# Softmax row sums moved to the score banks, first shared-expert product started earlier, and routing work reordered between the shared-expert steps

A Trainium2 kernel in raw Bass, reviewed for correctness before it was run.

## The reference

~~~python
import numpy as np
import jax
import jax.numpy as jnp
def _softmax(x, axis=-1):
    return jax.nn.softmax(x, axis=axis)
def _gelu(x):
    return jax.nn.gelu(x, approximate=True)
def _silu(x):
    return jax.nn.silu(x)
def _sigmoid(x):
    return jax.nn.sigmoid(x)
def _layernorm(x, axis=-1, eps=1e-05):
    m = jnp.mean(x, axis=axis, keepdims=True)
    v = jnp.var(x, axis=axis, keepdims=True)
    return (x - m) / jnp.sqrt(v + eps)
def _scatter_add(tgt, idx, src, axis=0):
    return tgt.at[idx].add(src)
def _segment_sum(src, seg, n):
    return jax.ops.segment_sum(src, seg, n)
kernel_name = 'mk_adaln_d1_jaxref_r8_e04ca5'
def setup_inputs(seed: int=0):
    np.random.seed(seed)
    _w = jnp.asarray
    def _L0_attn_setup():
        import jax, jax.numpy as jnp
        import numpy as np
        DIM = 256
        HEADS = 32
        WINDOW = 8
        B = 4
        N = 197
        def _local_mask(w, n):
            i = jnp.arange(n)[:, None]
            j = jnp.arange(n)[None, :]
            d = jnp.abs(i - j).astype(jnp.float32)
            in_win = (j >= i - w) & (j < i + w)
            return jnp.where(in_win, (w - d / 2.0) / w, 0.0)
        key = jax.random.key(seed)
        k1, k2, k3, k4 = jax.random.split(key, 4)
        x = jax.random.normal(k1, (B, N, DIM), dtype=jnp.float32)
        qkv_w = jax.random.normal(k2, (3 * DIM, DIM), dtype=jnp.float32) * 0.02
        proj_w = jax.random.normal(k3, (DIM, DIM), dtype=jnp.float32) * 0.02
        proj_b = jax.random.normal(k4, (DIM,), dtype=jnp.float32) * 0.02
        return {'x': x, 'qkv_w': qkv_w, 'proj_w': proj_w, 'proj_b': proj_b}
    _L0_attn_in = _L0_attn_setup()
    def _L0_ffn_setup():
        import jax, jax.numpy as jnp
        import numpy as np
        TOPK = 2
        def _mlp(x, w1, w2, w3):
            a = jnp.dot(x, w1.T).astype(jnp.float32)
            b = jnp.dot(x, w3.T).astype(jnp.float32)
            h = (jax.nn.silu(a) * b).astype(x.dtype)
            return jnp.dot(h, w2.T)
        key = jax.random.key(seed)
        ks = jax.random.split(key, 8)
        B, S, D, I, E = (4, 256, 256, 176, 16)
        SI = I * 2
        sc = 0.02
        return {'x': jax.random.normal(ks[0], (B, S, D), jnp.bfloat16), 'gate_w': jax.random.normal(ks[1], (E, D), jnp.float32) * sc, 'w1': jax.random.normal(ks[2], (E, I, D), jnp.bfloat16) * sc, 'w2': jax.random.normal(ks[3], (E, D, I), jnp.bfloat16) * sc, 'w3': jax.random.normal(ks[4], (E, I, D), jnp.bfloat16) * sc, 'sw1': jax.random.normal(ks[5], (SI, D), jnp.bfloat16) * sc, 'sw2': jax.random.normal(ks[6], (D, SI), jnp.bfloat16) * sc, 'sw3': jax.random.normal(ks[7], (SI, D), jnp.bfloat16) * sc}
    _L0_ffn_in = _L0_ffn_setup()
    _L0_c = _w((lambda *s: np.random.randn(*s).astype(np.float32) * 0.05)(8, 256))
    _L0_wmod = _w((lambda *s: np.random.randn(*s).astype(np.float32) * 0.05)(256, 6 * 256) * 256 ** (-0.5))
    _d = {'L0_attn_x': _L0_attn_in['x'], 'L0_attn_qkv_w': _L0_attn_in['qkv_w'], 'L0_attn_proj_w': _L0_attn_in['proj_w'], 'L0_attn_proj_b': _L0_attn_in['proj_b'], 'L0_ffn_gate_w': _L0_ffn_in['gate_w'], 'L0_ffn_w1': _L0_ffn_in['w1'], 'L0_ffn_w2': _L0_ffn_in['w2'], 'L0_ffn_w3': _L0_ffn_in['w3'], 'L0_ffn_sw1': _L0_ffn_in['sw1'], 'L0_ffn_sw2': _L0_ffn_in['sw2'], 'L0_ffn_sw3': _L0_ffn_in['sw3'], 'L0_c': _L0_c, 'L0_wmod': _L0_wmod}
    _x0 = _d['L0_attn_x']
    _d['L0_attn_x'] = jax.random.normal(jax.random.fold_in(jax.random.key(seed), 1), (8, 256, 256), dtype=_x0.dtype)
    del _x0
    return _d
def reference(L0_attn_x, L0_attn_qkv_w, L0_attn_proj_w, L0_attn_proj_b, L0_ffn_gate_w, L0_ffn_w1, L0_ffn_w2, L0_ffn_w3, L0_ffn_sw1, L0_ffn_sw2, L0_ffn_sw3, L0_c, L0_wmod):
    def _L0_attn_ref(x, qkv_w, proj_w, proj_b):
        import jax, jax.numpy as jnp
        import numpy as np
        DIM = 256
        HEADS = 32
        WINDOW = 8
        B = 4
        N = 197
        def _local_mask(w, n):
            i = jnp.arange(n)[:, None]
            j = jnp.arange(n)[None, :]
            d = jnp.abs(i - j).astype(jnp.float32)
            in_win = (j >= i - w) & (j < i + w)
            return jnp.where(in_win, (w - d / 2.0) / w, 0.0)
        Bb, Nn, C = x.shape
        H = HEADS
        hd = C // H
        scale = hd ** (-0.5)
        qkv = (x @ qkv_w.T).reshape(Bb, Nn, 3, H, hd).transpose(2, 0, 3, 1, 4)
        q, k, v = (qkv[0], qkv[1], qkv[2])
        attn = jnp.einsum('bhnd,bhmd->bhnm', q, k) * scale
        m = _local_mask(WINDOW, Nn)
        attn = jnp.where(m != 0.0, attn * m, -jnp.inf)
        attn = jax.nn.softmax(attn, axis=-1)
        out = jnp.einsum('bhnm,bhmd->bhnd', attn, v)
        out = out.transpose(0, 2, 1, 3).reshape(Bb, Nn, C)
        return out @ proj_w.T + proj_b
    def _L0_ffn_ref(x, gate_w, w1, w2, w3, sw1, sw2, sw3):
        import jax, jax.numpy as jnp
        import numpy as np
        TOPK = 2
        def _mlp(x, w1, w2, w3):
            a = jnp.dot(x, w1.T).astype(jnp.float32)
            b = jnp.dot(x, w3.T).astype(jnp.float32)
            h = (jax.nn.silu(a) * b).astype(x.dtype)
            return jnp.dot(h, w2.T)
        B, S, D = x.shape
        E = gate_w.shape[0]
        xf = x.reshape(-1, D)
        T = xf.shape[0]
        scores = jax.nn.sigmoid(jnp.dot(xf.astype(jnp.float32), gate_w.T))
        topv, topi = jax.lax.top_k(scores, TOPK)
        topv = topv / topv.sum(axis=-1, keepdims=True)
        dw = jnp.zeros((T, E), jnp.float32).at[jnp.arange(T)[:, None], topi].add(topv)
        y0 = _mlp(xf, sw1, sw2, sw3).astype(jnp.float32)
        def step(y, ws):
            e1, e2, e3, we = ws
            out = _mlp(xf, e1, e2, e3).astype(jnp.float32)
            return (y + out * we[:, None], None)
        y, _ = jax.lax.scan(step, y0, (w1, w2, w3, dw.T))
        return y.astype(x.dtype).reshape(B, S, D)
    x = L0_attn_x
    mod = (_silu(L0_c) @ L0_wmod).reshape(L0_c.shape[0], 6, 1, -1)
    sa, ca, ga, sb, cb, gb = (mod[:, 0], mod[:, 1], mod[:, 2], mod[:, 3], mod[:, 4], mod[:, 5])
    ga = (2 * (ga >= 0) - 1) * jnp.maximum(jnp.abs(ga), 0.25)
    gb = (2 * (gb >= 0) - 1) * jnp.maximum(jnp.abs(gb), 0.25)
    h = _layernorm(x, axis=-1) * (1 + ca) + sa
    x = x + ga * _L0_attn_ref(h, L0_attn_qkv_w, L0_attn_proj_w, L0_attn_proj_b)
    h = _layernorm(x, axis=-1) * (1 + cb) + sb
    x = x + gb * _L0_ffn_ref(h, L0_ffn_gate_w, L0_ffn_w1, L0_ffn_w2, L0_ffn_w3, L0_ffn_sw1, L0_ffn_sw2, L0_ffn_sw3)
    return x
_drawn_inputs = setup_inputs
def setup_inputs(seed=0):
    import zlib
    import numpy as np
    out = dict(_drawn_inputs(seed))
    spreads = {}
    factors = {'L0_attn_qkv_w': 8.0,
     'L0_attn_proj_w': 8.0,
     'L0_attn_proj_b': 8.0,
     'L0_ffn_gate_w': 8.0,
     'L0_ffn_w1': 8.0,
     'L0_ffn_w2': 8.0,
     'L0_ffn_w3': 8.0,
     'L0_ffn_sw1': 8.0,
     'L0_ffn_sw2': 8.0,
     'L0_ffn_sw3': 8.0,
     'L0_c': 5.675,
     'L0_wmod': 5.654}
    for name, (base, spread) in spreads.items():
        noise = np.random.default_rng([zlib.crc32(name.encode()), seed]).standard_normal(out[name].shape)
        drawn = base * np.exp(spread * noise) if base else spread * noise
        out[name] = jnp.asarray(drawn.astype(out[name].dtype))
    for name, factor in factors.items():
        out[name] = (out[name] * factor).astype(out[name].dtype)
    return out
~~~

## The kernel before

This version passed the check below.

Parts that the change does not touch are left out, as marked.

~~~python
from contextlib import ExitStack
import concourse.bass as bass
import numpy as np
from concourse import mybir
F32 = mybir.dt.float32
I32 = mybir.dt.int32
BF16 = mybir.dt.bfloat16
ALU = mybir.AluOpType
ACT = mybir.ActivationFunctionType
AX = mybir.AxisListType
B, N, D = 8, 256, 256
T = B * N
P = 128
C = D // P
TT = T // P
U = N // P
HEADS, HD, WIN = 32, 8, 8
QB = 16
KB = 2 * QB
GH = 8
OC = GH * HD
G = D // OC
BL = P // QB
NBLK = G * GH
PADN = WIN + N + WIN
EPS = 1e-5
E, I, SI, TOPK = 16, 176, 352, 2
IH = I // 2
SK = -(-SI // P)
PARTS = 3
PB = 32 * PARTS
NS = (T * TOPK + E * (P - 1)) // P
RING = 4
GT = 4
GROUPS = TT // GT
STAGE = 2 * C * 6 * D
REST = C * E * SI - STAGE
ROUND = (0, TT - 3 * U, TT)
ROUNDS = len(ROUND) - 1
MOST = max(z - a for a, z in zip(ROUND, ROUND[1:]))
ZEROED = 6
AHEAD = 2
NONE = 8192
FC = {}
# ... lines 45 to 49 left out
FCW = _w
BCW = P + U * BL * QB + 2 * P
def build(nc, x, wqkvT, projT, proj_b, cT, wmod, gateT, w13T, w2T, sw13T, sw2T, cf, cb, out):
    ctx = ExitStack()
    with ctx:
        def sb(name, shape, dt=F32):
            return ctx.enter_context(nc.sbuf_tensor(name, shape, dt))
        def sem(name):
            return ctx.enter_context(nc.semaphore(name))
# ... lines 59 to 109 left out
        region = sb("region", [P, 12288])
        at = C * GH * N
        qbd = region[:, 0:at].rearrange("p (c h n) -> p c h n", c=C, h=GH)
        kT = attn.take("c n", (C, PADN,))
        qT = attn.take("c n", (C, N,))
        vS = attn.take("u d", (U, D,))
        S = region[:, at:at + 2048].rearrange("p (u h q) -> p u h q", u=U, h=GH)
        PT = region[:, at + 2048:at + 4096].rearrange("p (u h q) -> p u h q", u=U, h=GH)
        vbd = region[:, at + 4096:at + 8192].rearrange("p (b o f) -> p b o f", o=G, f=OC)
        vbd_h = region[:, at + 4096:at + 8192].rearrange("p (b m h) -> p b m h", m=KB, h=GH)
        mx = sb("mx", [P, U, NBLK])
        rsum = attn.take("u c t", (U, C, P,))
        w13 = region[:, 0:C * E * SI].rearrange("p (c e i) -> p c e i", c=C, e=E)
        yk = region[:, 0:TOPK * TT * D].rearrange("p (k t d) -> p k t d", k=TOPK, t=TT)
        w2 = sb("w2", [IH, 2, E, D])
        OT = attn.take("u c t", (U, C, P,))
# ... lines 126 to 129 left out
        zeros = sb("zeros", [P, D])
        sw13 = sb("sw13", [P, C, 2 * SI])
        sw2 = sb("sw2", [P, SK, D])
        score = sb("score", [P, TT, E])
        cand = sb("cand", [P, MOST, E])
# ... lines 135 to 147 left out
        posf = sb("posf", [P, 2, TOPK * TT])
        act_g = late.take("j t", (2, GT * P,))
        hid_g = late.take("j f t", (2, SK, GT * P,))
        yg = late.take("j d", (2, D,))
        lane_oh = [xT[:, k, 0:T // 2].bitcast(BF16).rearrange("p (t l) -> p t l", l=P) for k in range(TOPK)]
        tile_oh = late.take("k s", (TOPK * TT, NS,), BF16)
        val = late.take("k v s", (TOPK * TT, 2, NS,), BF16)
# ... lines 155 to 162 left out
        hT2 = last.take("j k t", (2, 2, P,))
        yo = last.take("j d", (RING, D,))
        ident = cft[:, FC["ident"][0]:FC["ident"][1]]
        window = cft[:, FC["window"][0]:FC["window"][1]]
        octets = cft[:, FC["octets"][0]:FC["octets"][1]]
        nhalf = cft[:, FC["nhalf"][0]:FC["nhalf"][1]]
        rev, lane, tileno, turn, row1, one = (cft[:, FC[n][0]:FC[n][1]] for n in (
            "rev", "lane", "tile", "turn", "row1", "one"))
        identb = cbt[:, 0:P]
        before = cbt[:, BCW - 2 * P:BCW - P]
        onesb = cbt[:, BCW - P:BCW]
        addmask = cbt[:, P:P + U * BL * QB].rearrange("p (u b t) -> p u b t", u=U, t=QB)
        bank = [ctx.enter_context(nc.psum_tensor(f"bank{i}", [P, 1024], F32)) for i in range(4)]
        SP = [bank[0], bank[1]]
        ZP = [bank[2][:, u * 512:u * 512 + D].rearrange("p (c t) -> p c t", c=C) for u in range(U)]
        SM = [bank[2][:, u * 512 + D:u * 512 + 2 * D].rearrange("p (c t) -> p c t", c=C) for u in range(U)]
        M0 = bank[3][:, 0:512]
        M1 = bank[3][:, 512:1024]
        M = [M0, M1]
        MB = [M[u][:, 0:C * P].rearrange("p (c t) -> p c t", c=C) for u in range(U)]
        LG = M1[:, C * P:C * P + U * E].rearrange("p (u e) -> p u e", u=U)
        def SA(n):
            return bank[n % 2][:, 0:GT * P]
        def SB(n):
            return bank[n % 2][:, 512:512 + GT * P]
        UPS = 3
        def UP(s):
            k = s % UPS
            return bank[k // 2][:, (k % 2) * 512:(k % 2) * 512 + 2 * I]
        RTP = bank[1][:, 512:512 + C * P]
        def HT(s):
            return bank[2][0:IH, (s % 2) * 512:(s % 2) * 512 + 2 * P].rearrange("p (k t) -> p k t", t=P)
        def YP(s):
            return bank[3][:, (s % 2) * 512:(s % 2) * 512 + D]
        ranks = M0[:, C * P:C * P + (MOST + 1) * E]
        sitting = bank[2][:, 512:512 + 2 * NS]
        vd = nc.dram_tensor("vd", [2, PADN, D], F32, kind="Internal").ap()
        moddram = nc.dram_tensor("moddram", [B, 6 * D], F32, kind="Internal").ap()
        hslots = nc.dram_tensor("hslots", [NS * P, D], F32, kind="Internal").ap()
        hslots_t = hslots.rearrange("(s p) d -> p s d", p=P)
        yrows = nc.dram_tensor("yrows", [TOPK * T, D], F32, kind="Internal").ap()
        l2_st, l2_mv, l2_ve, l2_rs, l2_xn, l2_mu, l2_h = (sem("l2_" + n) for n in (
            "st", "mv", "ve", "rs", "xn", "mu", "h"))
        xT_p, xT_s, lg_p, lg_s = (sem(n) for n in ("xT_p", "xT_s", "lg_p", "lg_s"))
        ld_g, ld_sw, ld_w2, ld_ew, w_s = (sem(n) for n in ("ld_g", "ld_sw", "ld_w2", "ld_ew", "w_s"))
        su_p, su_s, su_m, sy_p, sy_s, sh_s = (sem("s" + n) for n in ("u_p", "u_s", "u_m", "y_p", "y_s", "h_s"))
        rt, ohb_s, rank_p, rank_s, pos_s, gate_s, row_w = (sem(n) for n in (
            "rt", "ohb_s", "rank_p", "rank_s", "pos_s", "gate_s", "row_w"))
        row_z = sem("row_z")
        val_s, slot_p, who_s, exp_s = (sem(n) for n in ("val_s", "slot_p", "who_s", "exp_s"))
        up_p, silu_s, hid_s, ht_p, ht_s, y_p = (sem("m_" + n) for n in ("up", "silu", "hid", "ht", "hts", "y"))
        ld_pb = sem("ld_pb")
        rT_p, rT_s, yo_s = (sem(n) for n in ("rT_p", "rT_s", "yo_s"))
        fetch = [sem(f"fetch{k}") for k in range(RING)]
        put = [sem(f"put{k}") for k in range(RING)]
        ld_y = [sem(f"ld_y{k}") for k in range(B)]
        f_a, f_b, f_c, f_d = (sem("f_" + n) for n in "abcd")
        ld_c, ld_w = (sem("ld_" + n) for n in ("c", "w"))
        ld_x = [sem(f"ld_x{k}") for k in range(B)]
        ld_wm = [sem(f"ld_wm{k}") for k in range(3)]
        mod_c = sem("mod_c")
        c_exp, c_den, c_inv, c_silu = (sem("c_" + n) for n in ("exp", "den", "inv", "silu"))
        mod_p, mod_r, g_sgn, g_abs, g_fin, modT_p, modT_s, mod_st, mod_ld, ld_gb = (sem(n) for n in (
            "mod_p", "mod_r", "g_sgn", "g_abs", "g_fin", "modT_p", "modT_s", "mod_st", "mod_ld", "ld_gb"))
        pads, v_z, q_e, v_w, v_e, pb_s = (sem(n) for n in ("pads", "v_z", "q_e", "v_w", "v_e", "pb_s"))
        ln_st, ln_mv, ln_ve, ln_rs, ln_xn = (sem("ln_" + n) for n in ("st", "mv", "ve", "rs", "xn"))
        hT_p, hT_s, q_p, q_s, k_p, k_s, v_p, v_s = (sem(n) for n in (
            "hT_p", "hT_s", "q_p", "q_s", "k_p", "k_s", "v_p", "v_s"))
        s_p, s_m, st_p, s_mx, s_sub = (sem("s_" + n) for n in ("p", "m", "t", "mx", "sub"))
        pt_p, pt_s, z_p, z_r, o_s, pr_p, ga_s, x1_s = (sem(n) for n in (
            "pt_p", "pt_s", "z_p", "z_r", "o_s", "pr_p", "ga_s", "x1_s"))
        st_out = sem("st_out")
        block = ctx.enter_context(nc.Block())
        def wait(eng, s, v):
            if not (isinstance(v, int) and v <= 0):
                eng.wait_ge(s, v)
        def over(main):
            for it in range(B):
                main(it, it == 0, min(2, B - 1 - it))
        x_t = x.rearrange("(t p) d -> p t d", p=P)
        @block.sync
        def _(sp):
            sp.dma_start(cts[:, :, :], cT.rearrange("(c p) b -> p c b", p=P)).then_inc(ld_c, 16)
            wmod_t = wmod.rearrange("(c p) n -> p c n", p=P)
            def load_wmod(k):
                sp.dma_start(wms[:, :, k * 512:(k + 1) * 512], wmod_t[:, :, k * 512:(k + 1) * 512]).then_inc(ld_wm[k], 16)
# ... lines 249 to 259 left out
            def spread_q(b):
                wait(sp, q_s, b + 1)
                wait(sp, s_p, U * b)
                for h in range(GH):
                    sp.dma_start(qbd[h:P:GH, :, h, :], qT[h:P:GH, :, :]).then_inc(q_e, 16)
            def values_out(b):
                wait(sp, v_s, b + 1)
                wait(sp, v_e, 16 * G * (b - 1))
                sp.dma_start(vd[b % 2, WIN:WIN + N].rearrange("(u p) d -> p u d", p=P), vS[:, :, :]).then_inc(v_w, 16)
            def values_in(b):
                wait(sp, v_w, 16 * (b + 1))
                wait(sp, z_p, U * b)
                for o in range(G):
                    rows = vd[b % 2, :, OC * o:OC * (o + 1)]
                    sp.dma_start(vbd[KB * o:KB * (o + 1), :, o, :],
                                 bass.AP(rows.tensor, rows.offset, [[D, KB], [QB * D, N // QB], [1, OC]])).then_inc(v_e, 16)
            def modulation(b):
                wait(sp, l2_h, b - 1)
# ... lines 278 to 299 left out
            def load_rows(s):
                if s == 0:
                    sp.wait_ge(row_w, 16 * TOPK * TT)
                if s == 0:
                    sp.wait_ge(su_m, SK * AHEAD)
                wait(sp, rT_p, s - RING + 1)
                sp.dma_start(rows[:, s % RING, :], hslots[P * s:P * s + P]).then_inc(fetch[s % RING], 16)
# ... lines 307 to 321 left out
        def _(gp):
# ... lines 323 to 335 left out
            def load_shared():
                gp.dma_start(sw13[:, :, :], sw13T).then_inc(ld_sw, 16)
                gp.dma_start(sw2[:, :, :], sw2T).then_inc(ld_sw, 16)
            def load_second(k):
                for e in range(0, E, E // 2):
# ... lines 341 to 356 left out
            def place_rows(r, i):
                if i == 0:
                    gp.wait_ge(pos_s, r + 1)
                k, t = divmod(i, ROUND[r + 1] - ROUND[r])
                t += ROUND[r]
                gp.indirect_dma_start(hslots, bass.IndirectOffsetOnAxis(ap=posi[:, 0, k * TT + t:k * TT + t + 1], axis=0),
                                      hx[:, t, :], None).then_inc(row_w, 16)
            def main(it, first, after):
                if not first:
                    modulated(it - 1)
                if after > 1:
                    rstd1(it + 2)
                if it == 0:
                    load_shared()
                elif it < 3:
                    load_second(it - 1)
                if after == 0:
                    gp.wait_ge(row_z, 16 * ZEROED)
                    for i in range(FIRST):
                        place_rows(0, i)
                rstd2(it)
            FIRST = 4
            rstd1(0)
            rstd1(1)
            over(main)
            for i in range(FIRST, TOPK * ROUND[1]):
                place_rows(0, i)
            for i in range(TOPK * (ROUND[2] - ROUND[1])):
                place_rows(1, i)
            def give(s):
                if s == 0:
                    gp.wait_ge(who_s, 2)
                wait(gp, yo_s, s + 1)
                gp.indirect_dma_start(yrows, bass.IndirectOffsetOnAxis(ap=sloti[:, s:s + 1], axis=0),
                                      yo[:, s % RING, :], None, bounds_check=TOPK * T - 1,
                                      oob_is_err=False).then_inc(put[s % RING], 16)
            for s in range(NS):
# ... lines 394 to 400 left out
        def _(act):
# ... lines 402 to 419 left out
            def keep_q(b):
                wait(act, q_p, b + 1)
                wait(act, q_e, 16 * GH * b)
                act.activation(qT[:, :, :].rearrange("p c n -> p (c n)"), M1, ACT.Copy).then_inc(q_s, 1)
            def keep_k(b):
# ... lines 425 to 433 left out
            def turned_h(b):
# ... lines 435 to 437 left out
                for u in range(U):
                    t = U * b + u
                    last = act.activation(xT[:, :, t * P:(t + 1) * P], MB[u], ACT.Copy)
                last.then_inc(xT_s, 1)
            def gate_exp(b):
                wait(act, lg_p, b + 1)
                act.activation(score[:, U * b:U * b + U, :], LG, ACT.Exp, scale=-1.0).then_inc(lg_s, 1)
            def exponent(it, u):
                n = U * it + u
                wait(act, pt_p, n + 1)
                wait(act, z_p, n - U + 1)
                act.activation(PT[:, u].rearrange("p h q -> p (h q)"), SP[u][:, :], ACT.Exp).then_inc(pt_s, 1)
            def main(it, first, after):
                if after:
                    scaled_h(it + 1)
                    keep_q(it + 1)
                exponent(it, 0)
                if after:
                    keep_k(it + 1)
                exponent(it, 1)
                if after:
                    keep_v(it + 1)
                if not first:
# ... lines 461 to 475 left out
            def silu_g(n):
                p = SI - (SK - 1) * P if n % SK == SK - 1 else P
                wait(act, su_p, n + 1)
                wait(act, su_m, n - 1)
                act.activation(act_g[0:p, n % 2, :], SA(n)[0:p], ACT.Silu).then_inc(su_s, 1)
            w13f = region[:, 0:C * E * SI]
            def widen(at, n, k, of):
# ... lines 483 to 489 left out
            silu_g(2)
            act.wait_ge(z_p, TT)
            act.wait_ge(ld_ew, 16)
            for n in range(3, SK * AHEAD):
# ... lines 494 to 521 left out
            def scaled_y(b):
# ... lines 523 to 528 left out
                last.then_inc(f_a, 1)
            for n in range(SK * AHEAD, SK * GROUPS):
                silu_g(n)
                if n >= SK * AHEAD + 2:
                    scaled_y(n - SK * AHEAD - 2)
            for b in range(SK * (GROUPS - AHEAD) - 2, B):
                scaled_y(b)
        @block.vector
        def _(dve):
# ... lines 538 to 563 left out
            dve.wait_ge(mod_p, 1)
            dve.tensor_copy(modrow[:, 0:D], bank[0][0:B, 0:D])
            dve.tensor_scalar(modrow[:, D:2 * D], bank[0][0:B, D:2 * D], 1.0, None, ALU.add).then_inc(mod_c, 1)
            ln1_stats(0)
            ln1_apply(0)
# ... lines 569 to 572 left out
            dve.wait_ge(mod_p, 3)
            dve.tensor_copy(modrow[:, 2 * D:4 * D], bank[0][0:B, 512:1024])
            dve.tensor_scalar(modrow[:, 4 * D:5 * D], bank[1][0:B, 0:D], 1.0, None, ALU.add)
            dve.tensor_copy(modrow[:, 5 * D:6 * D], bank[1][0:B, D:2 * D]).then_inc(mod_r, 1)
            dve.wait_ge(mod_r, 1)
            for i, k in enumerate((2, 5)):
                g = modrow[:, k * D:(k + 1) * D]
                dve.tensor_scalar(gtmp[:, i], g, 0.0, 2.0, ALU.is_ge, ALU.mult)
# ... lines 581 to 585 left out
            dve.wait_ge(g_abs, 1)
            for i, k in enumerate((2, 5)):
                last = dve.tensor_tensor(modrow[:, k * D:(k + 1) * D], gtmp[:, i], gtmp[:, 2 + i], ALU.mult)
            last.then_inc(g_fin, 1)
            def by_window(it, u):
                n = U * it + u
                wait(dve, s_p, n + 1)
                wait(dve, pt_p, n - U + 1)
                dve.tensor_tensor(S[:, u].rearrange("p h (b t) -> p h b t", t=QB),
                                  SP[u][:, :].rearrange("p (b h t) -> p h b t", b=BL, h=GH),
                                  window.unsqueeze(1).unsqueeze(1).to_broadcast([P, GH, BL, QB]), ALU.mult).then_inc(s_m, 1)
            def less_maximum(it, u):
                n = U * it + u
                wait(dve, st_p, n + 1)
                sv = SP[u][:, :].rearrange("p (k j) -> p k j", j=KB)
                dve.tensor_reduce(mx[:, u], sv, AX.X, ALU.max).then_inc(s_mx, 1)
                wait(dve, s_mx, n + 1)
                dve.tensor_tensor(S[:, u].rearrange("p h (o j) -> p (h o) j", j=KB), sv,
                                  mx[:, u, :].unsqueeze(2).to_broadcast([P, NBLK, KB]), ALU.subtract).then_inc(s_sub, 1)
            def over_sum(it, u):
                n = U * it + u
                wait(dve, z_p, n + 1)
                dve.reciprocal(rsum[:, u], SM[u]).then_inc(z_r, 1)
                wait(dve, z_r, n + 1)
                wait(dve, pr_p, n - U + 1)
                dve.tensor_tensor(OT[:, u], ZP[u], rsum[:, u], ALU.mult).then_inc(o_s, 1)
            def residual(it, u):
                n = U * it + u
                wait(dve, pr_p, n + 1)
                wait(dve, mod_ld, 16 * (it + 1))
                dve.tensor_tensor(ao[:, u], SP[u][:, 512:512 + D], modb[:, it % 2, 0:D], ALU.mult).then_inc(ga_s, 1)
                wait(dve, ga_s, n + 1)
                dve.tensor_tensor(xs[:, n, :], xs[:, n, :], ao[:, u], ALU.add).then_inc(x1_s, 1)
            def ln2_stats(it):
                wait(dve, x1_s, U * it + U)
                for u in range(U):
                    last = dve.bn_stats(bst2[:, u], xs[:, U * it + u, :])
                last.then_inc(l2_st, 1)
                wait(dve, l2_st, it + 1)
                for u in range(U):
# ... lines 626 to 678 left out
            def placed(r):
# ... lines 680 to 693 left out
                link(dve.tensor_tensor(last_shift, last_shift, keep, ALU.subtract))
            def main(it, first, after):
                if after == 0:
                    ranked(0)
# ... lines 698 to 718 left out
                over_sum(it, 1)
                if after:
                    by_window(it + 1, 0)
                residual(it, 1)
# ... lines 723 to 748 left out
            TK = TOPK * TT
            def gates():
                link(dve.tensor_tensor(den[:, :], top[:, 0], top[:, 1], ALU.add))
                link(dve.reciprocal(den[:, :], den[:, :]))
                dve.tensor_tensor(gatew[:, :, :], top[:, :, :], den[:, :].unsqueeze(1).to_broadcast([P, TOPK, TT]),
                                  ALU.mult).then_inc(gate_s, 1)
            def owners(r):
                link(dve.tensor_tensor(owner[:, :, :], tileno.unsqueeze(2).to_broadcast([P, NS, E]),
                                       behind[:, r + 1].unsqueeze(1).to_broadcast([P, NS, E]), ALU.is_ge))
# ... lines 758 to 767 left out
            def lane_onehot(k):
                wait(dve, su_p, SK * AHEAD)
                dve.tensor_tensor(lane_oh[k], lane.unsqueeze(1).to_broadcast([P, TT, P]),
                                  posf[:, 0, k * TT:(k + 1) * TT].unsqueeze(2).to_broadcast([P, TT, P]), ALU.is_equal)
            def tile_onehot():
                link(dve.tensor_tensor(tile_oh[:, :, :], tileno.unsqueeze(1).to_broadcast([P, TK, NS]),
                                       posf[:, 1].unsqueeze(2).to_broadcast([P, TK, NS]), ALU.is_equal))
                dve.tensor_tensor(val[:, :, 0], tile_oh[:, :, :], turn.unsqueeze(2).to_broadcast([P, TK, NS]), ALU.mult)
                dve.tensor_scalar(val[:, :, 1], tile_oh[:, :, :], row1, None, ALU.mult).then_inc(val_s, 1)
            def who():
# ... lines 778 to 783 left out
                dve.scalar_tensor_tensor(sloti[:, :], slot[:, 2], -1.0, slot[:, 3], ALU.add, ALU.add).then_inc(who_s, 1)
            def times_b(n):
                p = SI - (SK - 1) * P if n % SK == SK - 1 else P
                g, f = divmod(n, SK)
                wait(dve, su_s, n + 1)
                wait(dve, sy_p, GT * (g - 1))
                dve.tensor_tensor(hid_g[0:p, g % 2, f, :], act_g[0:p, n % 2, :], SB(n)[0:p], ALU.mult).then_inc(su_m, 1)
            def base(t):
                wait(dve, sy_p, t + 1)
                dve.tensor_tensor(yg[:, t % 2, :], YP(t), gbb[:, t // U, :], ALU.mult).then_inc(sy_s, 1)
                wait(dve, sy_s, t + 1)
                dve.tensor_tensor(xs[:, t, :], xs[:, t, :], yg[:, t % 2, :], ALU.add).then_inc(sh_s, 1)
            def bases(g):
                for t in range(GT * g, GT * g + GT):
                    base(t)
            dve.wait_ge(ld_gb, 16)
            times_b(0)
            times_b(1)
            chances(1)
            pick(0, 1)
            pick(1, 1)
            chosen(1)
            times_b(2)
            ranked(1)
            new_tiles(1)
            placed(1)
            times_b(3)
            owners(0)
            owners(1)
            owned()
            times_b(4)
            lanes()
            gates()
            times_b(5)
            bases(0)
            lane_onehot(0)
            bases(1)
            lane_onehot(1)
            tile_onehot()
            who()
            def rows_turned(s):
                wait(dve, rT_p, s + 1)
                wait(dve, up_p, s - 1)
                dve.tensor_copy(rT[:, s % 2].rearrange("p c t -> p (c t)"), RTP).then_inc(rT_s, 1)
            def hidden(s):
                wait(dve, silu_s, s + 1)
                wait(dve, ht_p, s - 1)
                dve.tensor_tensor(hid[:, s % 2, :], act_s[:, s % 2, :], UP(s)[:, I:2 * I], ALU.mult).then_inc(hid_s, 1)
            def finish(b):
                dve.wait_ge(f_c, b + 1)
                dve.wait_ge(sh_s, U * b + U)
                v = xs[:, U * b:U * b + U, :]
                dve.tensor_tensor(v, v, yk[:, 0, U * b:U * b + U, :], ALU.add).then_inc(f_d, 1)
            rows_turned(0)
            rows_turned(1)
            hidden(0)
# ... lines 840 to 852 left out
            for k in range(RING):
                dve.wait_ge(put[k], 16 * len(range(k, NS, RING)))
            times_b(6)
            times_b(7)
            times_b(8)
            combine(0)
            times_b(9)
            combine(1)
            finish(0)
            times_b(10)
            combine(2)
            finish(1)
            times_b(11)
            combine(3)
            finish(2)
# ... lines 868 to 885 left out
        def _(pe):
            pe.wait_ge(c_silu, 1)
            def modulate(j):
                pe.wait_ge(ld_wm[j], 16)
                o = bank[j // 2][0:B, (j % 2) * 512:(j % 2 + 1) * 512]
                for c in range(C):
                    last = pe.matmul(o, cts[:, c, :], wms[:, c, j * 512:(j + 1) * 512], start=c == 0, stop=c == C - 1)
# ... lines 893 to 928 left out
            def scores(it, u):
                n = U * it + u
                wait(pe, q_e, 16 * GH * (it + 1))
                wait(pe, k_s, it + 1)
                wait(pe, ga_s, n - U + 1)
                for turn in range(2):
                    for o in range(G):
                        half = (o + turn) % 2
                        pe.matmul(SP[u][KB * o:KB * (o + 1), half * 512:(half + 1) * 512], identb[:, KB * o:KB * (o + 1)],
                                  addmask[:, u, 4 * half:4 * half + 4].unsqueeze(2).to_broadcast([P, 4, GH, QB]),
                                  start=True, stop=False, skip_group_check=True)
                    for k in range(BL // 2):
                        for o in range(G):
                            c, s = divmod(o, 2)
                            b = k + BL // 2 * ((s + turn) % 2)
                            q0 = u * P + b * QB
                            last = pe.matmul(SP[u][KB * o:KB * (o + 1), b * P:(b + 1) * P],
                                             kT[OC * s:OC * (s + 1), c, q0:q0 + KB],
                                             qbd[OC * s:OC * (s + 1), c, :, q0:q0 + QB],
                                             start=False, stop=True, skip_group_check=True)
                last.then_inc(s_p, 1)
            def turn_s(it, u):
                wait(pe, s_m, U * it + u + 1)
                for h in range(GH):
                    last = pe.transpose(SP[u][:, h * P:(h + 1) * P], S[:, u, h, :], ident)
                last.then_inc(st_p, 1)
            def turn_p(it, u):
                wait(pe, s_sub, U * it + u + 1)
                for h in range(GH):
                    last = pe.transpose(SP[u][:, h * P:(h + 1) * P], S[:, u, h, :], ident)
                last.then_inc(pt_p, 1)
            def times_v(it, u):
                n = U * it + u
                wait(pe, pt_s, n + 1)
                wait(pe, v_e, 16 * G * (it + 1))
                wait(pe, o_s, n - U + 1)
                for b in range(BL):
                    for h in range(GH):
                        r, c = h % G, h // G
                        pe.matmul(ZP[u][KB * r:KB * (r + 1), c, b * QB:(b + 1) * QB],
                                  vbd_h[:, BL * u + b, :, h], PT[:, u, h, b * QB:(b + 1) * QB],
                                  start=True, stop=True, skip_group_check=True)
                for h in range(GH):
                    r, c = h % G, h // G
                    last = pe.matmul(SM[u][KB * r:KB * (r + 1), c, :], octets, PT[:, u, h, :],
                                     start=True, stop=True, skip_group_check=True)
                last.then_inc(z_p, 1)
            def project(it, u):
                n = U * it + u
                wait(pe, o_s, n + 1)
                if n == 0:
                    pe.wait_ge(pb_s, 2 * PARTS - 1)
                o = SP[u][:, 512:512 + D]
                pe.matmul(o, ones_row[:, :], pb3[:, :], start=True, stop=False)
                for c in range(C):
                    last = pe.matmul(o, OT[:, u, c, :], wpj[:, c, :], start=False, stop=c == C - 1)
                last.then_inc(pr_p, 1)
            def turn_h(b):
                wait(pe, l2_h, b + 1)
                wait(pe, k_s, min(b + 3, B))
                wait(pe, v_s, min(b + 3, B))
                wait(pe, xT_s, b)
                wait(pe, lg_s, b)
                wait(pe, rank_s, b - B + 3 if b < B - 1 else 0)
                for u in range(U):
                    for c in range(C):
                        last = pe.transpose(MB[u][:, c, :], hx[:, U * b + u, c * P:(c + 1) * P], ident)
                last.then_inc(xT_p, 1)
            def gate(b):
                wait(pe, xT_s, b + 1)
                if b == 0:
                    pe.wait_ge(ld_g, 16)
                for u in range(U):
                    t = U * b + u
                    for c in range(C):
                        last = pe.matmul(LG[:, u], xT[:, c, t * P:(t + 1) * P], gws[:, c, :], start=c == 0, stop=c == C - 1)
                last.then_inc(lg_p, 1)
            def count(r):
                pe.wait_ge(ohb_s, r + 1)
                pe.wait_ge(k_s, B)
                a, z = ROUND[r], ROUND[r + 1]
                n = z - a
                pe.matmul(ranks[:, 0:n * E], before, ohb[:, a:z, :].rearrange("p t e -> p (t e)"),
                          start=True, stop=False, skip_group_check=True)
                for t in range(n):
                    last = pe.matmul(ranks[:, (t + 1) * E:(n + 1) * E].rearrange("p (t e) -> p t e", e=E), onesb,
                                     ohb[:, a + t, :].unsqueeze(1).to_broadcast([P, n - t, E]), start=False,
                                     stop=t == n - 1, skip_group_check=True)
                last.then_inc(rank_p, 1)
            def main(it, first, after):
                if after:
                    turn_x(it + 1)
                else:
                    count(0)
                scores(it, 1)
                if after:
                    make_q(it + 1)
                turn_p(it, 0)
                turn_s(it, 1)
                if after:
                    make_k(it + 1)
                times_v(it, 0)
                turn_p(it, 1)
                if after:
                    make_v(it + 1)
                project(it, 0)
                if not first:
                    turn_h(it - 1)
                times_v(it, 1)
                if after:
                    scores(it + 1, 0)
                if not first:
                    gate(it - 1)
                project(it, 1)
                if after:
                    turn_s(it + 1, 0)
            turn_x(0)
            make_q(0)
            make_k(0)
            modulate(1)
            modulate(2)
            make_v(0)
            pe.wait_ge(mod_r, 1)
            scores(0, 0)
            turn_s(0, 0)
            over(main)
            def up_shared(n):
                g, f = divmod(n, SK)
                p = SI - (SK - 1) * P if f == SK - 1 else P
                wait(pe, su_m, n - 1)
                for half, o in enumerate((SA(n), SB(n))):
                    for c in range(C):
                        last = pe.matmul(o[0:p], sw13[:, c, half * SI + f * P:half * SI + f * P + p],
                                         xT[:, c, g * GT * P:(g + 1) * GT * P], start=c == 0, stop=c == C - 1)
                last.then_inc(su_p, 1)
            def down_shared(g):
                wait(pe, su_m, SK * (g + 1))
                for i in range(GT):
                    wait(pe, sy_s, GT * g + i - 1)
                    for f in range(SK):
                        p = SI - (SK - 1) * P if f == SK - 1 else P
                        last = pe.matmul(YP(i), hid_g[0:p, g % 2, f, i * P:(i + 1) * P], sw2[0:p, f, :],
                                         start=f == 0, stop=f == SK - 1)
                    last.then_inc(sy_p, 1)
            def sitters():
                pe.wait_ge(val_s, 1)
                for k in range(TOPK * TT):
                    last = pe.matmul(sitting, lane_oh[k // TT][:, k % TT, :], val[:, k].rearrange("p v s -> p (v s)"),
                                     start=k == 0, stop=k == TOPK * TT - 1)
                last.then_inc(slot_p, 1)
            pe.wait_ge(ld_sw, 32)
            pe.wait_ge(ga_s, TT)
            up_shared(0)
            up_shared(1)
            turn_h(B - 1)
            gate(B - 1)
            up_shared(2)
            count(1)
            up_shared(3)
            up_shared(4)
            up_shared(5)
            pe.wait_ge(lg_s, B)
            pe.wait_ge(rank_s, ROUNDS)
            for g in range(AHEAD):
                down_shared(g)
            sitters()
            def turn_rows(s):
                wait(pe, fetch[s % RING], 16 * (s // RING + 1))
                wait(pe, rT_s, s)
                for c in range(C):
                    last = pe.transpose(RTP[:, c * P:(c + 1) * P], rows[:, s % RING, c * P:(c + 1) * P], ident)
                last.then_inc(rT_p, 1)
            held = [pe.alloc_register(f"expert_of_tile{k}") for k in range(RING)]
            later = [pe.alloc_register(f"expert_of_late_tile{k}") for k in range(RING)]
# ... lines 1103 to 1120 left out
            def down(s):
# ... lines 1122 to 1126 left out
                last.then_inc(y_p, 1)
            pe.wait_ge(su_m, SK * AHEAD)
            pe.wait_ge(w_s, 7)
            pe.wait_ge(ld_w2, 64)
# ... lines 1131 to 1137 left out
            for s in range(NS):
# ... lines 1139 to 1145 left out
                if s == 0:
                    pe.wait_ge(sh_s, GT * AHEAD)
                down(s)
            pe.wait_ge(hid_s, NS)
            for n in range(SK * AHEAD, SK * GROUPS):
                up_shared(n)
            pe.wait_ge(yo_s, NS)
            for g in range(AHEAD, GROUPS):
                down_shared(g)
_OUT = (B, N, D)
def kernel(**inputs):
# ... lines 1157 to 1161 left out
    row = np.arange(P)
    t, j = np.arange(QB), np.arange(KB)
    d = j[:, None] - WIN - t[None, :]
    inside = (d >= -WIN) & (d < WIN)
# ... lines 1166 to 1168 left out
    cf[:, slice(*FC["window"])] = np.tile(m, (G, 1))
# ... lines 1170 to 1183 left out
    cb[:, P:P + U * BL * QB] = np.tile(np.where(ok, 0.0, -1e30).reshape(KB, -1), (G, 1))
# ... lines 1185 to 1212 left out
    args = {k: nc.dram_tensor(k, v.shape, mybir.dt.from_np(v.dtype), kind="ExternalInput").ap()
            for k, v in arrays.items()}
    out = nc.dram_tensor("out", (T, D), F32, kind="ExternalOutput").ap()
# ... lines 1216 to 1219 left out
~~~

## The change

The row-sum products of attention move out of the bank that holds the value products into the finished score banks. They are issued first under their own semaphore `sm_p`, so the reciprocal overlaps the value products. The first shared-expert product starts in the last attention trip, as soon as the first half's residual has released `bank[0]`. On VectorE, routing steps (`owners`, `tile_onehot`, `gates`) are redistributed among the `times_b` and `bases` steps to keep TensorE fed, and six row scatters instead of four are issued early.

~~~diff
--- before.py
+++ after.py
@@ -174,9 +174,9 @@
         addmask = cbt[:, P:P + U * BL * QB].rearrange("p (u b t) -> p u b t", u=U, t=QB)
         bank = [ctx.enter_context(nc.psum_tensor(f"bank{i}", [P, 1024], F32)) for i in range(4)]
         SP = [bank[0], bank[1]]
         ZP = [bank[2][:, u * 512:u * 512 + D].rearrange("p (c t) -> p c t", c=C) for u in range(U)]
-        SM = [bank[2][:, u * 512 + D:u * 512 + 2 * D].rearrange("p (c t) -> p c t", c=C) for u in range(U)]
+        SM = [SP[u][:, 0:D].rearrange("p (c t) -> p c t", c=C) for u in range(U)]
         M0 = bank[3][:, 0:512]
         M1 = bank[3][:, 512:1024]
         M = [M0, M1]
         MB = [M[u][:, 0:C * P].rearrange("p (c t) -> p c t", c=C) for u in range(U)]
@@ -228,10 +228,10 @@
         ln_st, ln_mv, ln_ve, ln_rs, ln_xn = (sem("ln_" + n) for n in ("st", "mv", "ve", "rs", "xn"))
         hT_p, hT_s, q_p, q_s, k_p, k_s, v_p, v_s = (sem(n) for n in (
             "hT_p", "hT_s", "q_p", "q_s", "k_p", "k_s", "v_p", "v_s"))
         s_p, s_m, st_p, s_mx, s_sub = (sem("s_" + n) for n in ("p", "m", "t", "mx", "sub"))
-        pt_p, pt_s, z_p, z_r, o_s, pr_p, ga_s, x1_s = (sem(n) for n in (
-            "pt_p", "pt_s", "z_p", "z_r", "o_s", "pr_p", "ga_s", "x1_s"))
+        pt_p, pt_s, sm_p, z_p, z_r, o_s, pr_p, ga_s, x1_s = (sem(n) for n in (
+            "pt_p", "pt_s", "sm_p", "z_p", "z_r", "o_s", "pr_p", "ga_s", "x1_s"))
         st_out = sem("st_out")
         block = ctx.enter_context(nc.Block())
         def wait(eng, s, v):
             if not (isinstance(v, int) and v <= 0):
@@ -374,9 +374,9 @@
                     gp.wait_ge(row_z, 16 * ZEROED)
                     for i in range(FIRST):
                         place_rows(0, i)
                 rstd2(it)
-            FIRST = 4
+            FIRST = 6
             rstd1(0)
             rstd1(1)
             over(main)
             for i in range(FIRST, TOPK * ROUND[1]):
@@ -603,11 +603,12 @@
                 dve.tensor_tensor(S[:, u].rearrange("p h (o j) -> p (h o) j", j=KB), sv,
                                   mx[:, u, :].unsqueeze(2).to_broadcast([P, NBLK, KB]), ALU.subtract).then_inc(s_sub, 1)
             def over_sum(it, u):
                 n = U * it + u
-                wait(dve, z_p, n + 1)
+                wait(dve, sm_p, n + 1)
                 dve.reciprocal(rsum[:, u], SM[u]).then_inc(z_r, 1)
                 wait(dve, z_r, n + 1)
+                wait(dve, z_p, n + 1)
                 wait(dve, pr_p, n - U + 1)
                 dve.tensor_tensor(OT[:, u], ZP[u], rsum[:, u], ALU.mult).then_inc(o_s, 1)
             def residual(it, u):
                 n = U * it + u
@@ -797,31 +798,31 @@
                 for t in range(GT * g, GT * g + GT):
                     base(t)
             dve.wait_ge(ld_gb, 16)
             times_b(0)
+            owners(0)
             times_b(1)
             chances(1)
             pick(0, 1)
             pick(1, 1)
             chosen(1)
             times_b(2)
+            times_b(3)
             ranked(1)
             new_tiles(1)
             placed(1)
-            times_b(3)
-            owners(0)
+            times_b(4)
             owners(1)
             owned()
-            times_b(4)
             lanes()
-            gates()
             times_b(5)
+            tile_onehot()
             bases(0)
             lane_onehot(0)
             bases(1)
             lane_onehot(1)
-            tile_onehot()
             who()
+            gates()
             def rows_turned(s):
                 wait(dve, rT_p, s + 1)
                 wait(dve, up_p, s - 1)
                 dve.tensor_copy(rT[:, s % 2].rearrange("p c t -> p (c t)"), RTP).then_inc(rT_s, 1)
@@ -961,18 +962,19 @@
                 n = U * it + u
                 wait(pe, pt_s, n + 1)
                 wait(pe, v_e, 16 * G * (it + 1))
                 wait(pe, o_s, n - U + 1)
-                for b in range(BL):
-                    for h in range(GH):
-                        r, c = h % G, h // G
-                        pe.matmul(ZP[u][KB * r:KB * (r + 1), c, b * QB:(b + 1) * QB],
-                                  vbd_h[:, BL * u + b, :, h], PT[:, u, h, b * QB:(b + 1) * QB],
-                                  start=True, stop=True, skip_group_check=True)
                 for h in range(GH):
                     r, c = h % G, h // G
                     last = pe.matmul(SM[u][KB * r:KB * (r + 1), c, :], octets, PT[:, u, h, :],
                                      start=True, stop=True, skip_group_check=True)
+                last.then_inc(sm_p, 1)
+                for b in range(BL):
+                    for h in range(GH):
+                        r, c = h % G, h // G
+                        last = pe.matmul(ZP[u][KB * r:KB * (r + 1), c, b * QB:(b + 1) * QB],
+                                  vbd_h[:, BL * u + b, :, h], PT[:, u, h, b * QB:(b + 1) * QB],
+                                  start=True, stop=True, skip_group_check=True)
                 last.then_inc(z_p, 1)
             def project(it, u):
                 n = U * it + u
                 wait(pe, o_s, n + 1)
@@ -1002,8 +1004,17 @@
                     t = U * b + u
                     for c in range(C):
                         last = pe.matmul(LG[:, u], xT[:, c, t * P:(t + 1) * P], gws[:, c, :], start=c == 0, stop=c == C - 1)
                 last.then_inc(lg_p, 1)
+            def up_shared(n):
+                g, f = divmod(n, SK)
+                p = SI - (SK - 1) * P if f == SK - 1 else P
+                wait(pe, su_m, n - 1)
+                for half, o in enumerate((SA(n), SB(n))):
+                    for c in range(C):
+                        last = pe.matmul(o[0:p], sw13[:, c, half * SI + f * P:half * SI + f * P + p],
+                                         xT[:, c, g * GT * P:(g + 1) * GT * P], start=c == 0, stop=c == C - 1)
+                last.then_inc(su_p, 1)
             def count(r):
                 pe.wait_ge(ohb_s, r + 1)
                 pe.wait_ge(k_s, B)
                 a, z = ROUND[r], ROUND[r + 1]
@@ -1038,8 +1049,12 @@
                 if after:
                     scores(it + 1, 0)
                 if not first:
                     gate(it - 1)
+                if not after:
+                    pe.wait_ge(ld_sw, 32)
+                    pe.wait_ge(ga_s, TT - 1)
+                    up_shared(0)
                 project(it, 1)
                 if after:
                     turn_s(it + 1, 0)
             turn_x(0)
@@ -1051,17 +1066,8 @@
             pe.wait_ge(mod_r, 1)
             scores(0, 0)
             turn_s(0, 0)
             over(main)
-            def up_shared(n):
-                g, f = divmod(n, SK)
-                p = SI - (SK - 1) * P if f == SK - 1 else P
-                wait(pe, su_m, n - 1)
-                for half, o in enumerate((SA(n), SB(n))):
-                    for c in range(C):
-                        last = pe.matmul(o[0:p], sw13[:, c, half * SI + f * P:half * SI + f * P + p],
-                                         xT[:, c, g * GT * P:(g + 1) * GT * P], start=c == 0, stop=c == C - 1)
-                last.then_inc(su_p, 1)
             def down_shared(g):
                 wait(pe, su_m, SK * (g + 1))
                 for i in range(GT):
                     wait(pe, sy_s, GT * g + i - 1)
@@ -1075,17 +1081,15 @@
                 for k in range(TOPK * TT):
                     last = pe.matmul(sitting, lane_oh[k // TT][:, k % TT, :], val[:, k].rearrange("p v s -> p (v s)"),
                                      start=k == 0, stop=k == TOPK * TT - 1)
                 last.then_inc(slot_p, 1)
-            pe.wait_ge(ld_sw, 32)
             pe.wait_ge(ga_s, TT)
-            up_shared(0)
             up_shared(1)
             turn_h(B - 1)
             gate(B - 1)
             up_shared(2)
+            up_shared(3)
             count(1)
-            up_shared(3)
             up_shared(4)
             up_shared(5)
             pe.wait_ge(lg_s, B)
             pe.wait_ge(rank_s, ROUNDS)
~~~

## The check

The check is the build for the chip, then a run in the instruction-level simulator with its race detector on. The run must end, and the outputs must be finite and agree with the reference within bounds. The ways it can end:

A. it passes
B. a data race: two accesses to the same memory (SBUF, PSUM or DRAM) that nothing orders, a PSUM bank conflict among them
C. a semaphore race: a wait that different increments can meet, or an increment or clear that is not ordered with a wait and can change what the wait sees
D. deadlock or hang: instructions wait on each other for ever, whether the build finds the cycle, the simulator stops, or the run times out
E. NaN or inf turns up in an output or on the way
F. wrong values: finite, but they differ from the reference by more than the check allows
G. a read of memory that was never written or still holds another tile's data, or an access out of bounds
H. the build refuses the kernel: no space, an operand or instruction that the hardware rules do not allow, or a check of the builder such as low-precision accumulation
I. the chip stops the program with an error

## The review, before the run

**SM in SP[u] (safe).** `times_v` waits `pt_s` n+1, so ScalarE has finished reading `SP[u]` before the sums land in columns 0–255. `project` and `residual` use columns 512–767, a different 2 KiB bank. The next `scores(it+1, u)` waits `ga_s`, which follows `pr_p`, `o_s` and the reciprocal. While VectorE reads `SM[u]`, TensorE writes `ZP[u]` in `bank[2]`.

**sm_p and z_p (safe).** Each is raised once per (it, u), 16 in all, by one engine. `over_sum` takes `sm_p` n+1 before the reciprocal and `z_p` n+1 before reading `ZP[u]`. `z_p` now sits on the last value product, after all reads of `PT` and `vbd`, so `exponent`, `values_in` and `act.wait_ge(z_p, TT)` stay covered.

**Early up_shared(0).** It writes both halves of `bank[0]`. `ga_s` ≥ TT-1 = 15 means `residual(7,0)` has read its last column there. `xT` tiles 0–3 were finished before `gate(6)` (`xT_s` 7). `ld_sw` 32 moved along with it. The wait cannot cycle: `pr_p` 15 and `sm_p`/`z_p` 16 are raised earlier in TensorE order.

A weaker point is that `silu_g(0)` may now write `act_g` (arena `late`) while `OT[:,1]`, `rsum[:,1]` and `ao[:,1]` (arena `attn`) are live. The old start waited for `ga_s` 16. The offsets are in lines left out, so this stays open.

**Deadlock in the reordered tail (none found).** `up_shared(3)` needs `su_m` 2. `times_b(3)` needs `su_s` 4, and `count(1)` needs `ohb_s` 2 from `chosen(1)`, which precedes `times_b(2)`. `ranked(1)` then finds `rank_p` 2. `up_shared(4)` and `up_shared(5)` need `su_m` 3 and 4. `gates()` after `who()` only delays `gate_s`; no visible step before it needs that. `FIRST = 6` stays below `TOPK * ROUND[1]` = 20, and both loops use it.

**lane_oh against sitters (least trust).** `sitters` reads `lane_oh[k // TT]` and `val` behind one wait, `pe.wait_ge(val_s, 1)`. `lane_onehot(k)` raises no semaphore. The only increment of `val_s` is on the last instruction of `tile_onehot`.

Before the change the order was `bases(0)`, `lane_onehot(0)`, `bases(1)`, `lane_onehot(1)`, `tile_onehot()`. In that order `val_s` also covered both lane tables. Now `tile_onehot()` runs straight after `times_b(5)`, so `val_s` is 1 before either lane table is written.

Other waits ahead of `sitters` might rescue it. `lg_s`, `rank_s` and `su_m` 6 all come before the lane work. `down_shared(1)` waits `sy_s` up to GT*1 + 3 - 1 = 6, which is `base(5)`. That lies after `lane_onehot(0)`, so `lane_oh[0]` is ordered. `lane_onehot(1)` comes after `base(7)`, and no TensorE wait covers it.

The timing makes them meet. The last `down_shared(1)` product raises `sy_p` 8 and TensorE goes straight into `sitters`. VectorE still has two 256-element operations of `base(7)` and then a 2048-element compare. TensorE reaches k = 16, the first use of `lane_oh[1]`, after sixteen products of 94 columns.

Those bytes are `xT[:, 1, 0:1024]` viewed as bf16, so TensorE reads halves of old fp32 activations while VectorE writes the table. Nothing orders the two. If allowed to run on, `slot`, `sloti` and the row scatter would be wrong as well.

**tile_oh and val written earlier.** They have their own space within `late`, and VectorE has passed `residual(7,1)`. **owners(0) earlier** needs only `behind[:, 1]` from round 0, assuming its scratch is not shared with `pick` or `chosen`.

**Numerics** are unchanged: same products, same accumulation, every `SM` product with `start=True`.

A 3%, B 90%, C 1%, D 1%, E 1%, F 2%, G 1%, H 1%, I 0%.

Forecast: B.

## The result

The version produced NaN or inf.

~~~text
NonfiniteError: xT_region has 30 nan elements, 0.18310546875%
~~~

## The repair

A later version passed the same check. Against the failing version:

~~~diff
--- before.py
+++ after.py
@@ -763,19 +763,19 @@
                 dve.tensor_scalar(expert[:, 1:NS + 1], expert[:, 1:NS + 1], E - 1, None, ALU.bitwise_and).then_inc(exp_s, 1)
             def lanes():
                 dve.wait_ge(pos_s, ROUNDS)
                 link(dve.tensor_scalar(posi[:, 1], posi[:, 0], P - 1, None, ALU.bitwise_and))
                 link(dve.tensor_scalar(posi[:, 2], posi[:, 0], P.bit_length() - 1, None, ALU.arith_shift_right))
                 link(dve.tensor_copy(posf[:, :, :], posi[:, 1:3]))
             def lane_onehot(k):
                 wait(dve, su_p, SK * AHEAD)
                 dve.tensor_tensor(lane_oh[k], lane.unsqueeze(1).to_broadcast([P, TT, P]),
-                                  posf[:, 0, k * TT:(k + 1) * TT].unsqueeze(2).to_broadcast([P, TT, P]), ALU.is_equal)
+                                  posf[:, 0, k * TT:(k + 1) * TT].unsqueeze(2).to_broadcast([P, TT, P]), ALU.is_equal).then_inc(val_s, 1)
             def tile_onehot():
                 link(dve.tensor_tensor(tile_oh[:, :, :], tileno.unsqueeze(1).to_broadcast([P, TK, NS]),
                                        posf[:, 1].unsqueeze(2).to_broadcast([P, TK, NS]), ALU.is_equal))
                 dve.tensor_tensor(val[:, :, 0], tile_oh[:, :, :], turn.unsqueeze(2).to_broadcast([P, TK, NS]), ALU.mult)
                 dve.tensor_scalar(val[:, :, 1], tile_oh[:, :, :], row1, None, ALU.mult).then_inc(val_s, 1)
             def who():
                 dve.wait_ge(slot_p, 1)
                 dve.wait_ge(exp_s, 1)
                 dve.tensor_copy(slot[:, 0:2], sitting.rearrange("p (k s) -> p k s", k=2)).then_inc(who_s, 1)
@@ -1071,19 +1071,19 @@
                 wait(pe, su_m, SK * (g + 1))
                 for i in range(GT):
                     wait(pe, sy_s, GT * g + i - 1)
                     for f in range(SK):
                         p = SI - (SK - 1) * P if f == SK - 1 else P
                         last = pe.matmul(YP(i), hid_g[0:p, g % 2, f, i * P:(i + 1) * P], sw2[0:p, f, :],
                                          start=f == 0, stop=f == SK - 1)
                     last.then_inc(sy_p, 1)
             def sitters():
-                pe.wait_ge(val_s, 1)
+                pe.wait_ge(val_s, 1 + TOPK)
                 for k in range(TOPK * TT):
                     last = pe.matmul(sitting, lane_oh[k // TT][:, k % TT, :], val[:, k].rearrange("p v s -> p (v s)"),
                                      start=k == 0, stop=k == TOPK * TT - 1)
                 last.then_inc(slot_p, 1)
             pe.wait_ge(ga_s, TT)
             up_shared(1)
             turn_h(B - 1)
             gate(B - 1)
             up_shared(2)
~~~

## Which parts matter

Each of these was run through the same check:

- only the part of the repair at lines 772 to 772 (from `posf[:, 0, k * TT:(k + 1) * TT].unsqueeze(2).to_broadcast([P, TT, P]),`) of the failing version: produced NaN or inf, as before
- only the part of the repair at lines 1080 to 1080 (from `pe.wait_ge(val_s, 1)`) of the failing version: deadlocked ("DeadlockException: Deadlock detected! / simulate(): machine quiescent with 43 timeline(s) still parked — deadlock: /   core 0 I-1001: parked on DeviceAcquire { device: Engine { engine: Activation, component: WAIT_STAGE }, role: OTHER, parts: DeviceParts { mask: 65535, mode: 0 } }")

## Why

**The fault.** `sitters` multiplies `lane_oh[k // TT][:, k % TT, :]` by `val[:, k]` for 32 values of k, and it waits only once: `pe.wait_ge(val_s, 1)`. In the failing version the only increment of `val_s` stands on the last instruction of `tile_onehot()`. `lane_onehot(k)` raises nothing.

In the earlier version `tile_onehot()` came after `lane_onehot(1)` in the VectorE stream, so `val_s` = 1 also meant that both lane tables were written. The change moved `tile_onehot()` to just after `times_b(5)`, ahead of both. From then on `val_s` = 1 says nothing about them.

**Which table is exposed.** Before `sitters`, TensorE runs `down_shared(1)`. Its last wait on `sy_s` is GT·1 + 3 − 1 = 6, raised by `base(5)`. That lies in `bases(1)`, after `lane_onehot(0)`, so `lane_oh[0]` is still ordered.

`lane_onehot(1)` comes after `base(7)`, and no TensorE wait ahead of its use in `sitters` covers it. `lane_oh[1]` is first used at k = 16. By then TensorE has issued sixteen products of 2·NS = 94 columns. VectorE still has two 256-element operations and a 2048-element compare to do after `sy_p` reaches 8.

**The arithmetic of the message.** 30 elements at 0.18310546875% means 16384 elements in all, which is 128 × 128, the size of one lane tile. Until it is rewritten, the tile holds fp32 activations of `xT` viewed as bf16.

Half of the 16384 elements, 8192, are the low 16 bits of an fp32 number, close to random. A bf16 whose exponent bits are all ones turns up once in 256 patterns, so about 32 are expected, nearly all NaN. The count of 30 fits a tile not yet written at all.

A fp32 tile read by `gate` also has 16384 elements. The repair decides for `sitters`, because it changes only that ordering and the later version passed.

**The repair.** It has two halves, and both are needed.
- `lane_onehot` gains `.then_inc(val_s, 1)`. Alone, it still gave NaN: `tile_onehot()` is the first to raise `val_s`, which is enough for the old wait of 1.
- The wait becomes `pe.wait_ge(val_s, 1 + TOPK)`, which is 3. Alone, it deadlocked: `val_s` never passes 1. In code order VectorE's single increment in `tile_onehot()` comes first, then `who()` with `dve.wait_ge(slot_p, 1)`. On TensorE the wait for 3 stands before the increment of `slot_p`. TensorE waits for increments that exist nowhere, and VectorE waits for TensorE. The printed line names a parked Activation engine, only one of 43 timelines.

Together they are a cure. Three increments exist, and 3 is reached only when `val` and both lane tables are written. Putting `tile_onehot()` back after `lane_onehot(1)` should also do it (not run).

**What has nothing to do with it.** The move of `SM`, `sm_p`, the early `up_shared(0)`, `FIRST = 6` and the other reorderings all stay in the version that passed.

**Not settled.** The message does not say which k read the tile. It also does not show why no race was reported first. The likely reason is that the NaN was found at the read, before the conflicting write completed.

## On a chip

Yes, it could do harm on a chip. The Trainium skill's page "Trainium Architecture — The Big Picture" says engines run in parallel and synchronise only through semaphores, and the code has none between `lane_onehot(1)` and its reader, so TensorE could multiply by stale activation bits and spoil `sitting`, from which `sloti` and the row scatter are computed. No chip run is shown, and whether the read comes too early depends on timing.

## The review in hindsight

The review named the cause in full. It saw that "`lane_onehot(k)` raises no semaphore", that `tile_onehot()` had moved ahead of both tables, and that `sy_s` 6 saves `lane_oh[0]` but not `lane_oh[1]`. Counting that last wait was the deciding step.

It chose B where the run gave E, with E at 1%. The review stopped at "TensorE reads halves of old fp32 activations", followed by "`slot`, `sloti` and the row scatter would be wrong as well". Nothing shown contradicts either statement, but the review did not ask whether the stale bytes were finite, and its forecast took the unordered access to be reported first.

The declaration was enough to answer the first question: `xT[:, k, 0:T // 2].bitcast(BF16)`. The low halves of these fp32 activations are nearly random bits, so about 8192 / 256 = 32 per tile are NaN or inf when read as bf16. The review's own timing had TensorE reading before VectorE had finished, which gives a check for non-finite operands its chance. Which check speaks first cannot be read from the kernel, but 1% for E was far too low.

## What to carry to other kernels

When a producer is moved within an engine's stream, list every buffer that its semaphore covered only through program order, and check each reader's wait again. When adding increments to a semaphore, recheck every wait on it and, in the same step, raise each one that must cover the new increments: here the increments alone left the NaN, and the larger wait alone deadlocked. When an unordered read would hit a buffer reused under another dtype, work out what the old bits look like in the new type, because low halves of fp32 read as bf16 can be NaN.
